# A change to a kernel

A Trainium2 kernel in raw Bass. Each change is traced through the code before it is run; then its result is given, and at the end why.

## The inputs

The reference program's inputs, by name, type and shape:

~~~text
x: float32 [4, 256, 256]
ctx_512: float32 [4, 256, 64]
g_xattn: float32 [1]
g_ffn: float32 [1]
L0_xattn_W0: float32 [8, 64, 32]
L0_xattn_a_self0: float32 [8, 32]
L0_xattn_a_neigh0: float32 [8, 32]
L0_xattn_b0: float32 [8, 32]
L0_xattn_W1: float32 [8, 256, 32]
L0_xattn_a_self1: float32 [8, 32]
L0_xattn_a_neigh1: float32 [8, 32]
L0_xattn_b1: float32 [8, 32]
L0_ffn_Wg1: float32 [8, 256]
L0_ffn_Wg2: float32 [8, 8]
L0_ffn_Wup: float32 [8, 128, 256]
L0_ffn_bup: float32 [8, 128]
L0_ffn_Wdown: float32 [8, 256, 128]
L0_ffn_bdown: float32 [8, 256]
~~~

## The kernel

This version passes the check below. Parts that the changes do not touch are left out, as marked.

~~~python
from contextlib import ExitStack
import numpy as np
import concourse.bass as bass
from concourse import mybir
ALU = mybir.AluOpType
ACT = mybir.ActivationFunctionType
AX = mybir.AxisListType
F32 = mybir.dt.float32
F32R = mybir.dt.float32r
BF16 = mybir.dt.bfloat16
I32 = mybir.dt.int32
U32 = mybir.dt.uint32
P = 128
B, N, D = 4, 256, 256
FIN = 64
H, FO = 8, 32
E, HE = 8, 128
T = B * N
NT = T // P
C = N // P
STEPS = B * E
WARM_MMS = 12
PICK_LAG = 8
DOWN_LAG = PICK_LAG + 3
SILU_SLOTS = PICK_LAG + 2
HID_SLOTS = 4
SCORE_PLACE = (5, 6, 6, 6)
WQ = 4
EQ = E // WQ
KS = 32 + 2 * E
EPS = 1e-5
MASK = 1e10
LRELU = 0.2
PK_B0, PK_GATE, PK_BUP, PK_WG1, PK_WG2 = 0, 2, 4, 12, 28
PK = PK_WG2 + E * E
def build(nc, x, ctx_t, w0, small, w1, bias_2, b0_r, b1_r, wup, wdown, bdown_2, check_w, avec, out):
    with ExitStack() as stack:
        def sb(name, shape, dt=F32):
            return stack.enter_context(nc.sbuf_tensor(name, shape, dt))
        def sem(name):
            return stack.enter_context(nc.semaphore(name))
        x_sb = sb("x_sb", [P, NT, D])
        ctx_sb = sb("ctx_sb", [P, T])
# ... lines 44 to 48 left out
        gates = sb("gates", [P, 2])
        w0_sb = sb("w0_sb", [P, H * FO])
# ... lines 51 to 53 left out
        wdown_sb = sb("wdown_sb", [P, E, D])
        bdown_sb = sb("bdown_sb", [P, D])
# ... lines 56 to 58 left out
        wdown_hi, wdown_lo = sb("wdown_hi", [P, E, D], F32R), sb("wdown_lo", [P, E, D], F32R)
        bdown_parts = sb("bdown_parts", [P, D], F32R)
# ... lines 61 to 66 left out
        pick = sb("pick", [P, E, P], F32R)
        expert_no = sb("expert_no", [P, E])
# ... lines 69 to 78 left out
        xa = sb("xa", [P, NT, D])
# ... lines 80 to 106 left out
        lidx = sb("lidx", [P, NT, 8], U32)
        lidx_f = sb("lidx_f", [P, NT, 8])
        ldiff = sb("ldiff", [P, NT])
        lth = sb("lth", [P, NT])
        prob = sb("prob", [P, 2, NT])
        hit = sb("hit", [P, 2, NT, E])
        score = sb("score", [P, NT, E])
        score_hi = sb("score_hi", [P, NT, E], F32R)
        score_parts = sb("score_parts", [P, NT, 4, 32])
        score_t = sb("score_t", [P, B, N], F32R)
        act_sb = sb("act_sb", [P, SILU_SLOTS, N])
        hid = sb("hid", [P, 2, N])
        hid_hi, hid_lo = sb("hid_hi", [P, HID_SLOTS, N], F32R), sb("hid_lo", [P, HID_SLOTS, N], F32R)
        out_sb = sb("out_sb", [P, NT, D])
        pick_f = out_sb[:, 0:E * P // D, :].rearrange("k a (b n) -> k (a b) n", n=P)
        def slots(t):
            flat = t.rearrange("p b c n -> p (b c n)") if len(t.shape) == 4 else t.rearrange("p a b -> p (a b)")
            return [flat[:, k * C * N:(k + 1) * C * N].rearrange("p (c n) -> p c n", c=C) for k in range(4)]
# ... lines 125 to 136 left out
        att = sb("att", [P, 2, C, H])
        nmax = sb("nmax", [P, C])
        psum_p = sb("psum_p", [P, C])
        rsum = sb("rsum", [P, C])
        bank = stack.enter_context(nc.psum_tensor("bank", [P, 8, 512], F32))
        CHECK_COL = C * P
        TURN, TWICE, FEAT0, FEAT1, GATHER = (2, 2, 2, 7), (0, 0, 6, 7), (6, 7, 4, 6), (1, 3, 1, 3), ((4, 5), (5, 5), (6, 6), (7, 7))
        XT, ROUTE, UP, PICK, DOWN = 0, 2, (4, 5), (1, 3), (6, 7)
        x_in = [sem(f"x_in{b}") for b in range(B)]
        ctx_ld, ctx2_ld, w0_ld, small_ld, w1_ld, bias_ld, wup_ld, wdown_ld, bdown_ld, check_ld = (
            sem(n) for n in ("ctx_ld", "ctx2_ld", "w0_ld", "small_ld", "w1_ld", "bias_ld", "wup_ld", "wdown_ld", "bdown_ld", "check_ld"))
        warm_rdy, warm_mm = sem("warm_rdy"), sem("warm_mm")
        raw_zero, ident_bf_rdy, ident_rdy, pick_raw, pick_rdy, consts_rdy, ones_r_rdy, gates_rdy, bias_zero, bdown_zero, score_zero, ctx_ones, w0_zero = (
            sem(n) for n in ("raw_zero", "ident_bf_rdy", "ident_rdy", "pick_raw", "pick_rdy", "consts_rdy", "ones_r_rdy",
                             "gates_rdy", "bias_zero", "bdown_zero", "score_zero", "ctx_ones", "w0_zero"))
        wup_hi_rdy, wup_lo_rdy = sem("wup_hi_rdy"), sem("wup_lo_rdy")
        wdown_hi_rdy, wdown_lo_rdy, bdown_hi_rdy, bdown_rdy, wg1_hi_rdy, wg1_lo_rdy, bias_hi_rdy, bias_rdy = (
            sem(n) for n in ("wdown_hi_rdy", "wdown_lo_rdy", "bdown_hi_rdy", "bdown_rdy", "wg1_hi_rdy", "wg1_lo_rdy",
                             "bias_hi_rdy", "bias_rdy"))
        top_rdy, onehot_rdy, onehot2_rdy, turn_mm, onehot_t_rdy, onehot_t2_rdy, twice_mm, source0_rdy, source_rdy = (
            sem(n) for n in ("top_rdy", "onehot_rdy", "onehot2_rdy", "turn_mm", "onehot_t_rdy", "onehot_t2_rdy", "twice_mm",
                             "source0_rdy", "source_rdy"))
        feat0_mm, neg0_rdy, exp0_rdy, h1_rdy = (sem(n) for n in ("feat0_mm", "neg0_rdy", "exp0_rdy", "h1_rdy"))
        feat1_mm, neg1_rdy, exp1_rdy, z_rdy, z_hi_rdy, z_lo_rdy, gather_mm, xa_rdy = (
            sem(n) for n in ("feat1_mm", "neg1_rdy", "exp1_rdy", "z_rdy", "z_hi_rdy", "z_lo_rdy", "gather_mm", "xa_rdy"))
# ... lines 162 to 181 left out
        block = stack.enter_context(nc.Block())
        VEC_HEAD = 5
        VEC_LAYER = 4 + H * VEC_HEAD
        VEC_GRAPH = 6 + 2 * VEC_LAYER
        LOGIT_STEPS = 2 + C
        SCORE_STEPS = 9
        FIRST_STEPS = 9
        def pair(b):
            return slice(C * b, C * b + C)
        def act_out(n):
            return act_sb[:, n % SILU_SLOTS, :]
        def down_sums(b, t):
            return bank[:, UP[0], 0:D] if (b, t) == (B - 1, 1) else bank[:, DOWN[b % 2], t * D:(t + 1) * D]
        def turned_bank(b):
            return bank[:, TURN[b], 0:N].bitcast(BF16).rearrange("p (c n) -> p c n", c=C)
        def both(k):
            return bank[:, k, :].rearrange("p (c n) -> p c n", c=C)
        def quarter(q):
            return slice(q * EQ * HE, (q + 1) * EQ * HE), slice(q * EQ, (q + 1) * EQ)
        def on_general(eng, body):
            eng.wait_ge(flag_rdy, 1)
            v = eng.value_load(flag[0:1, 0:1])
            with eng.If(v != 0):
                body()
            with eng.Else():
                eng.wait_ge(flag_rdy, 1)
            eng.wait_ge(flag_rdy, 1)
        @block.sync
        def _(sp):
            def load_x(b):
                sp.dma_start(x_sb[:, pair(b), :], x[b].rearrange("(c p) d -> p c d", p=P)).then_inc(x_in[b], 16)
            load_x(0)
            sp.dma_start(ctx_sb[0:FIN, N:T], ctx_t[:, N:T]).then_inc(ctx2_ld, 16)
            sp.dma_start(w1_sb[:], w1).then_inc(w1_ld, 16)
            sp.wait_ge(bias_zero, 1)
            sp.dma_start(bias_sb[0:33:32, :], bias_2).then_inc(bias_ld, 16)
            load_x(1)
            load_x(2)
            sp.dma_start(small_sb[:], small).then_inc(small_ld, 16)
            load_x(3)
            sp.dma_start(wup_sb[:], wup).then_inc(wup_ld, 16)
            sp.dma_start(wdown_sb[:], wdown).then_inc(wdown_ld, 16)
            sp.wait_ge(bdown_zero, 1)
            sp.dma_start(bdown_sb[0:2 * E, :], bdown_2).then_inc(bdown_ld, 16)
            sp.dma_start(bdown_sb[32:KS, :], bdown_2).then_inc(bdown_ld, 16)
            sp.dma_start(check_sb[:], check_w).then_inc(check_ld, 16)
            sp.dma_start(a_sb[:], avec.rearrange("k h o -> h k o")).then_inc(check_ld, 16)
            def store(run):
                for b in range(B - 1):
                    sp.wait_ge(out_rdy, NT * run + C * (b + 1))
                    sp.dma_start(out[b].rearrange("(c p) d -> p c d", p=P), out_sb[:, pair(b), :]).then_inc(stored, 16)
                for t in range(C):
                    sp.wait_ge(out_rdy, NT * (run + 1) - C + t + 1)
                    sp.dma_start(out[B - 1, t * P:(t + 1) * P, :], out_sb[:, NT - C + t, :]).then_inc(stored, 16)
                sp.wait_ge(stored, 16 * (B - 1 + C) * (run + 1))
            store(0)
            def general():
                sp.dma_start(b_bc[:, 0, :], b0_r.broadcast_to([P, H * FO])).then_inc(g_bc_ld, 16)
                sp.dma_start(b_bc[:, 1, :], b1_r.broadcast_to([P, H * FO])).then_inc(g_bc_ld, 16)
                for k in range(4):
                    sp.dma_start(a_bc[k][:, 0, :], avec[k].rearrange("h o -> (h o)").rearrange("(a n) -> a n", a=1)
                                 .broadcast_to([P, H * FO])).then_inc(g_bc_ld, 16)
                with sp.Fori(0, B) as b:
                    sp.wait_ge(g_xa, b + 1)
                    sp.dma_start(ctxt_b, ctx_t[:, bass.ds(b * N, N)]).then_inc(g_graph_ld, 16)
                store(1)
            on_general(sp, general)
        def row_power(pool, run, b):
            nb = run * B + b
            pool.wait_ge(veps_rdy, 2 * nb + 2)
            nc.gpsimd.tensor_tensor(rstd[:, pair(b)], veps[:, pair(b)], powers[:, 0:C], ALU.pow).then_inc(rstd_rdy, 1)
            pool.wait_ge(rstd_rdy, nb + 1)
            nc.gpsimd.tensor_tensor(shift[:, pair(b)], nmean[:, pair(b)], rstd[:, pair(b)], ALU.mult).then_inc(shift_rdy, 1)
# ... lines 255 to 259 left out
            def link(ins, chained=True):
                done[0] += 1
                ins.then_inc(score_step, 1)
                if chained:
                    pool.wait_ge(score_step, done[0])
# ... lines 265 to 286 left out
        def _(pool):
# ... lines 288 to 301 left out
            nc.gpsimd.iota(expert_no[:], pattern=[[1, E]], base=0, channel_multiplier=0,
                           allow_small_or_imprecise_dtypes=True).then_inc(consts_rdy, 1)
            nc.gpsimd.memset(ones[:], 1.0).then_inc(consts_rdy, 1)
            nc.gpsimd.memset(powers[:, 0:NT], -0.5).then_inc(consts_rdy, 1)
            nc.gpsimd.memset(powers[:, NT:2 * NT], 0.5).then_inc(consts_rdy, 1)
            pool.wait_ge(consts_rdy, 4)
            def rows_onehot(b):
                for t in range(C * b, C * b + C):
                    pool.wait_ge(top_rdy, t + 1)
                    nc.gpsimd.tensor_scalar(onehot[:, t, :], x_sb[:, t, :], top[:, t, 0:1], None,
                                            ALU.is_equal).then_inc(onehot2_rdy, 1)
            rows_onehot(1)
            rows_onehot(2)
            def wup_part(q):
                cols, _ = quarter(q)
                pool.wait_ge(wup_hi_rdy, q + 1)
                nc.gpsimd.tensor_tensor(wup_lo[:, :, cols], wup_sb[:, :, cols], wup_hi[:, :, cols].bitcast(F32),
                                        ALU.subtract).then_inc(wup_lo_rdy, 1)
            def wdown_part(q):
                _, es = quarter(q)
                pool.wait_ge(wdown_hi_rdy, q + 1)
                nc.gpsimd.tensor_tensor(wdown_lo[:, es, :], wdown_sb[:, es, :], wdown_hi[:, es, :].bitcast(F32),
                                        ALU.subtract).then_inc(wdown_lo_rdy, 1)
            wup_part(0)
            row_power(pool, 0, 0)
            rows_onehot(3)
            wup_part(1)
            wup_part(2)
            wup_part(3)
            row_power(pool, 0, 1)
            wdown_part(0)
            wdown_part(1)
            row_power(pool, 0, 2)
            wdown_part(2)
            wdown_part(3)
            row_power(pool, 0, 3)
            scores(pool, 0, 1)
            done = [0]
            def link(ins):
                done[0] += 1
                ins.then_inc(check_step, 1)
                pool.wait_ge(check_step, done[0])
            def tt(o, a, b, op):
                link(nc.gpsimd.tensor_tensor(o, a, b, op))
            def ts(o, a, *rest):
                link(nc.gpsimd.tensor_scalar(o, a, *rest))
# ... lines 348 to 379 left out
            def general():
                for b in range(B):
                    row_power(pool, 1, b)
                for b in range(1, B):
                    scores(pool, 1, b)
            on_general(pool, general)
        def act_xt(act, run, b):
            act.wait_ge(xt_mm, run * B + b + 1)
            nc.scalar.copy(xt_hi[:, b, :, :], both(XT)).then_inc(xt_hi_rdy, 1)
        def act_norm(act, run, b, tiles):
            act.wait_ge(shift_rdy, run * B + b + 1)
            for t in tiles:
                nc.scalar.activation(xn[:, C * b + t, :], xa[:, C * b + t, :], ACT.Identity, bias=shift[:, C * b + t:C * b + t + 1],
                                     scale=rstd[:, C * b + t:C * b + t + 1]).then_inc(xn2_rdy, 1)
        def act_gate(act, run, b):
            act.wait_ge(gate_in_rdy, run * B + b + 1)
            nc.scalar.activation(gate_h[:, pair(b), :], gate_in[:, pair(b), :], ACT.Tanh).then_inc(gate_h_rdy, 1)
        def act_diff(act, run, b):
            act.wait_ge(ldiff_rdy, run * B + b + 1)
            nc.scalar.activation(lth[:, pair(b)], ldiff[:, pair(b)], ACT.Tanh, scale=0.5).then_inc(lth_rdy, 1)
# ... lines 400 to 412 left out
        def act_experts(act, run, extra):
            for i in range(STEPS + PICK_LAG):
                b, e = i // E, i % E
                if i < STEPS:
                    act_silu(act, run, i)
                    if b >= 1 and e == 2:
                        act_gate(act, run, b)
                    if b >= 1 and e == 3:
                        act_diff(act, run, b)
                if i >= PICK_LAG:
                    act_hid(act, run, i - PICK_LAG)
                if e == 2 and b + 1 < B:
                    act_norm(act, run, b + 1, range(C))
                if e == 4 and b + 1 < B:
                    act_xt(act, run, b + 1)
                for step in extra.get(i, ()):
                    step()
                if run == 0 and 12 <= i < 12 + NT:
                    t = i - 12
                    nc.scalar.activation(out_sq(t), x_sb[:, t, :], ACT.Square, accum_out=xsq[:, t:t + 1]).then_inc(xsq_rdy, 1)
        def out_sq(t):
            return h1[:, t // 2, t % 2, :]
        @block.scalar
        def _(act):
            act.dma_start(ctx_sb[0:FIN, 0:N], ctx_t[:, 0:N]).then_inc(ctx_ld, 16)
            act.wait_ge(w0_zero, 1)
            act.dma_start(w0_sb[0:FIN + 1, :], w0).then_inc(w0_ld, 16)
            nc.scalar.preload_act_table(ACT.Exp)
            def bias_part():
                act.wait_ge(bias_ld, 16)
                nc.scalar.copy(bias_parts[:], bias_sb[:]).then_inc(bias_hi_rdy, 1)
            def turned(b):
                act.wait_ge(turn_mm, b + 1)
                nc.scalar.copy(onehot_t[:, b, :, :], turned_bank(b)).then_inc(onehot_t_rdy, 1)
            def source_copy(b):
                act.wait_ge(twice_mm, b + 1)
                nc.scalar.copy(source_r[:, b - 1, :, :], both(TWICE[b])).then_inc(source_rdy, 1)
            def z_part(b):
                act.wait_ge(z_rdy, b + 1)
                nc.scalar.copy(z_hi[:, b - 1, :, :], elu_exp[:, b, :, :]).then_inc(z_hi_rdy, 1)
            def minus0(b):
                act.wait_ge(feat0_mm, b + 1)
                nc.scalar.activation(elu_exp[:, b, :, :], both(FEAT0[b]), ACT.Relu, scale=-1.0).then_inc(neg0_rdy, 1)
            def exp0(b):
                act.wait_ge(neg0_rdy, b + 1)
                nc.scalar.activation(elu_exp[:, b, :, :], elu_exp[:, b, :, :], ACT.Exp, scale=-1.0).then_inc(exp0_rdy, 1)
            def minus1(b):
                act.wait_ge(feat1_mm, b + 1)
                nc.scalar.activation(elu_exp[:, b, :, :], both(FEAT1[b]), ACT.Relu, scale=-1.0).then_inc(neg1_rdy, 1)
            def exp1(b):
                act.wait_ge(neg1_rdy, b + 1)
                nc.scalar.activation(elu_exp[:, b, :, :], elu_exp[:, b, :, :], ACT.Exp, scale=-1.0).then_inc(exp1_rdy, 1)
            def wup_part(q):
                cols, _ = quarter(q)
                act.wait_ge(wup_ld, 16)
                nc.scalar.copy(wup_hi[:, :, cols], wup_sb[:, :, cols]).then_inc(wup_hi_rdy, 1)
            minus0(0)
            exp0(0)
            bias_part()
# ... lines 472 to 492 left out
            wup_part(2)
            minus1(2)
            exp1(2)
            act_gate(act, 0, 0)
            z_part(2)
            minus1(3)
            exp1(3)
            wup_part(3)
            nc.scalar.preload_act_table(ACT.Silu)
            act_diff(act, 0, 0)
            source_copy(3)
            act_experts(act, 0, {0: [lambda: z_part(3)]})
            def general():
                with act.Fori(0, B) as b:
                    act.wait_ge(g_vec, b * VEC_GRAPH + 1)
                    nc.scalar.activation(grstd[:], gve[:], ACT.Sqrt).then_inc(g_sqrt, 1)
                    for l in range(2):
                        act.wait_ge(g_feat_mm, b * 2 + (l + 1))
                        nc.scalar.copy(feat, bank[:, 0, :]).then_inc(g_feat, 1)
                        with act.Fori(0, H) as h:
                            turn = b * (2 * H) + h + (l * H + 1)
                            act.wait_ge(g_max, turn)
                            for c in range(C):
                                nc.scalar.activation(pr[:, c, :], sc2[:, c, :], ACT.Exp, bias=nmax[:, c:c + 1],
                                                     accum_out=psum_p[:, c:c + 1]).then_inc(g_exp, 1)
                            act.wait_ge(g_alpha_mm, turn)
                            nc.scalar.copy(alpha_t, bank[:, 2, :]).then_inc(g_alpha_t, 1)
                        act.wait_ge(g_z, b * 2 + (l + 1))
                        nc.scalar.activation(gneg, gz, ACT.Relu, scale=-1.0).then_inc(g_neg, 1)
                        act.wait_ge(g_neg, b * 2 + (l + 1))
                        nc.scalar.activation(gexp, gneg, ACT.Exp, scale=-1.0).then_inc(g_zexp, 1)
                        if l == 0:
                            act.wait_ge(g_h_mm, b + 1)
                            nc.scalar.copy(gh_t, bank[:, 4, :]).then_inc(g_h_t, 1)
                act_norm(act, 1, 0, (1,))
                act_xt(act, 1, 0)
                act_gate(act, 1, 0)
                act_diff(act, 1, 0)
                act_experts(act, 1, {})
# ... lines 532 to 565 left out
        def pe_peaks_turn(pe):
            pe.wait_ge(peaks_rdy, 1)
            pe.wait_ge(gate_in_rdy, 3)
            nc.tensor.transpose(bank[:, ROUTE, CHECK_COL:CHECK_COL + P], peaks[:], ident[:]).then_inc(peaks_mm, 1)
        def pe_peaks_spread(pe):
            pe.wait_ge(peak_diag_rdy, 1)
            nc.tensor.matmul(bank[:, ROUTE, CHECK_COL:CHECK_COL + 8], ones[:], peak_diag[:, 0:8],
                             start=True, stop=True).then_inc(peaks_all_mm, 1)
        def pe_good_count(pe):
            pe.wait_ge(good_rdy, 1)
            pe.wait_ge(score_t_rdy, B)
            nc.tensor.matmul(bank[:, ROUTE, CHECK_COL:CHECK_COL + NT], ones[:], good[:],
                             start=True, stop=True).then_inc(good_mm, 1)
        def pe_up(pe, run, k):
            n = run * STEPS + k
            b, e = k // E, k % E
            cols = slice(e * HE, (e + 1) * HE)
            if n >= 2:
                pe.wait_ge(silu_rdy, n - 1)
            else:
                pe.wait_ge(xa_rdy, C * (n + 1))
            if n < E and n % EQ == 0:
                pe.wait_ge(wup_lo_rdy, n // EQ + 1)
            if e == 0:
                pe.wait_ge(xt_hi_rdy, run * B + b + 1)
            dst = bank[:, UP[n % 2], 0:N]
            for c in range(C):
# ... lines 593 to 599 left out
        def pe_pick(pe, run, k):
            n = run * STEPS + k
            b, e = k // E, k % E
            if e == 0:
                pe.wait_ge(score_t_rdy, run * B + b + 1)
            if n == 0:
                pe.wait_ge(pick_rdy, 1)
            if n < 2:
                pe.wait_ge(z_rdy, n + 3)
            if n >= 2:
                pe.wait_ge(hid_rdy, n - 1)
            nc.tensor.matmul(bank[:, PICK[n % 2], 0:N], pick[:, e, :], score_t[:, b, :], start=True, stop=True).then_inc(pick_mm, 1)
        def pe_down(pe, run, k):
            n = run * STEPS + k
            b, e = k // E, k % E
            nb = run * B + b
            if n == 0:
                pe.wait_ge(bdown_rdy, 1)
            if n < E and n % EQ == 0:
                pe.wait_ge(wdown_lo_rdy, n // EQ + 1)
# ... lines 620 to 666 left out
        def _(pe):
# ... lines 668 to 706 left out
            def feat1(b, t):
# ... lines 708 to 715 left out
                if (b, t) == (0, 0):
                    pe.wait_ge(ones_r_rdy, 1)
                    pe.wait_ge(bias_rdy, 1)
                mm = nc.tensor.matmul(dst, ones_r[:, 0:P], bias_parts[:], start=False, stop=True)
                if t == C - 1:
                    mm.then_inc(feat1_mm, 1)
            def gather(b):
                if b == 0:
                    pe.wait_ge(h1_rdy, 3)
                if b == 1:
                    pe.wait_ge(xa_rdy, C)
                if b == 0:
                    pe.wait_ge(source0_rdy, 1)
                    pe.wait_ge(z_rdy, 1)
                else:
                    pe.wait_ge(source_rdy, b)
                    pe.wait_ge(z_lo_rdy, b)
# ... lines 733 to 773 left out
            def general():
                with pe.Fori(0, B) as b:
                    for l in range(2):
                        if l == 0:
                            pe.wait_ge(g_graph_ld, b * 16 + 16)
                        else:
                            pe.wait_ge(g_h_t, b + 1)
                        for j in range(C):
                            dst = bank[:, 0, j * D:(j + 1) * D]
                            if l == 0:
                                mm = nc.tensor.matmul(dst, ctxt_b[:, j * P:(j + 1) * P], w0_sb[0:FIN, :], start=True, stop=True)
                            else:
                                for c in range(C):
                                    mm = nc.tensor.matmul(dst, gh_t[:, c, j * P:(j + 1) * P], w1_sb[:, c, :],
                                                          start=(c == 0), stop=(c == C - 1))
                        mm.then_inc(g_feat_mm, 1)
                        with pe.Fori(0, H) as h:
                            turn = b * (2 * H) + h + (l * H + 1)
                            pe.wait_ge(g_diag, turn)
                            for j in range(C):
                                mm = nc.tensor.matmul(bank[:, 1, j * P:(j + 1) * P], ones[:], diag[:, j, :],
                                                      start=True, stop=True)
                            mm.then_inc(g_row_mm, 1)
                            pe.wait_ge(g_alpha, turn * 2)
                            for i in range(C):
                                for j in range(C):
                                    mm = nc.tensor.transpose(bank[:, 2, j * N + i * P:j * N + (i + 1) * P],
                                                             alpha[:, i, j * P:(j + 1) * P], ident[:])
                            mm.then_inc(g_alpha_mm, 1)
                            pe.wait_ge(g_alpha_t, turn)
                            for i in range(C):
                                for j in range(C):
                                    mm = nc.tensor.matmul(bank[:, 3, bass.ds(h * FO + i * D, FO)],
                                                          alpha_t[:, j, i * P:(i + 1) * P],
                                                          feat[:, j, bass.ds(h * FO, FO)],
                                                          start=(j == 0), stop=(j == C - 1))
                            mm.then_inc(g_out_mm, 1)
                        if l == 0:
                            pe.wait_ge(g_h, b * 2 + 1)
                            for i in range(C):
                                for c in range(C):
                                    mm = nc.tensor.transpose(bank[:, 4, c * N + i * P:c * N + (i + 1) * P],
                                                             gh[:, i, c * P:(c + 1) * P], ident[:])
                            mm.then_inc(g_h_mm, 1)
                pe_xt(pe, 1, 0)
                pe_gate(pe, 1, 0)
                pe_experts(pe, 1, {})
            on_general(pe, general)
        def dve_stats(dve, run, b):
            for t in range(C * b, C * b + C):
                if run == 0:
                    dve.wait_ge(xa_rdy, t + 1)
                nc.vector.bn_stats(stat[:, t, :], xa[:, t, :]).then_inc(stat_rdy, 1)
            for t in range(C * b, C * b + C):
                dve.wait_ge(stat_rdy, NT * run + t + 1)
                nc.vector.bn_aggr(mv[:, t, :], stat[:, t, :]).then_inc(mv_rdy, 1)
            dve.wait_ge(mv_rdy, C * (run * B + b + 1))
            nc.vector.tensor_scalar(veps[:, pair(b)], mv[:, pair(b), 1], EPS, None, ALU.add).then_inc(veps_rdy, 1)
            nc.vector.tensor_scalar(nmean[:, pair(b)], mv[:, pair(b), 0], -1.0, None, ALU.mult).then_inc(veps_rdy, 1)
        def dve_norm(dve, run):
            dve.wait_ge(rstd_rdy, run * B + 1)
            nc.vector.tensor_scalar(xn[:, 0, :], xa[:, 0, :], mv[:, 0, 0:1], rstd[:, 0:1],
                                    ALU.subtract, ALU.mult).then_inc(xn_rdy, 1)
        def dve_xt(dve, run, b):
            dve.wait_ge(xt_hi_rdy, run * B + b + 1)
            nc.vector.tensor_tensor(xt_lo[:, b, :, :], both(XT), xt_hi[:, b, :, :].bitcast(F32), ALU.subtract).then_inc(xt_lo_rdy, 1)
        def dve_gate_sum(dve, run, b):
            dve.wait_ge(gate_mm, run * B + b + 1)
            nc.vector.tensor_reduce(gate_in[:, pair(b), :],
                                    bank[:, ROUTE, 0:C * 2 * E].rearrange("p (t k e) -> p t e k", t=C, k=2),
                                    AX.X, ALU.add).then_inc(gate_in_rdy, 1)
        def dve_logits(dve, run, b):
            nb = run * B + b
            r = pair(b)
            done = [nb * LOGIT_STEPS]
            def link(ins, chained=True):
                done[0] += 1
                ins.then_inc(logit_step, 1)
                if chained:
                    dve.wait_ge(logit_step, done[0])
            dve.wait_ge(gate_h_rdy, nb + 1)
            link(nc.vector.tensor_tensor(gate_prod[:],
                                         gate_h[:, r, :].rearrange("p t (a k) -> p t a k", a=1).broadcast_to([P, C, E, E]),
                                         wg2_sb.rearrange("p (a e) k -> p a e k", a=1).broadcast_to([P, C, E, E]), ALU.mult))
            link(nc.vector.tensor_reduce(logits[:, r, :], gate_prod[:], AX.X, ALU.add))
            for t in range(C * b, C * b + C):
                link(nc.vector.max(ltop[:, t, :], logits[:, t, :]), t == C * b + C - 1)
            nc.vector.tensor_tensor(ldiff[:, r], ltop[:, r, 0], ltop[:, r, 1], ALU.subtract).then_inc(ldiff_rdy, 1)
            for t in range(C * b, C * b + C):
                nc.vector.max_index(lidx[:, t, :], ltop[:, t, :], logits[:, t, :]).then_inc(lidx_rdy, 1)
            assert done[0] == (nb + 1) * LOGIT_STEPS
        def dve_route(dve, run):
            r = pair(0)
            done = [run * FIRST_STEPS]
            def link(ins, chained=True):
                done[0] += 1
                ins.then_inc(first_step, 1)
                if chained:
                    dve.wait_ge(first_step, done[0])
            dve.wait_ge(lidx_rdy, C * (run * B + 1))
            link(nc.vector.tensor_copy(lidx_f[:, r, 0:2], lidx[:, r, 0:2]), False)
            dve.wait_ge(lth_rdy, run * B + 1)
            link(nc.vector.tensor_scalar(prob[:, 0, r], lth[:, r], 0.5, 0.5, ALU.mult, ALU.add), False)
            link(nc.vector.tensor_scalar(prob[:, 1, r], lth[:, r], -0.5, 0.5, ALU.mult, ALU.add))
            for k in range(2):
                for t in range(C):
                    link(nc.vector.tensor_scalar(hit[:, k, t, :], expert_no[:], lidx_f[:, t, k:k + 1], prob[:, k, t:t + 1],
                                                 ALU.is_equal, ALU.mult), k == 1 and t == C - 1)
            link(nc.vector.tensor_tensor(score[:, r, :], hit[:, 0, r, :], hit[:, 1, r, :], ALU.add))
            link(nc.vector.tensor_copy(score_hi[:, r, :], score[:, r, :]))
            if run >= 1:
                dve.wait_ge(score_mm, run * B)
            else:
                dve.wait_ge(score_zero, 1)
            hi, whole = (v.rearrange("p t (a e) -> p t a e", a=1).broadcast_to([P, C, 2, E])
                         for v in (score_hi[:, r, :].bitcast(F32), score[:, r, :]))
            nc.vector.tensor_copy(score_parts[:, r, 0:2, 0:E], hi).then_inc(score_rdy, 1)
            nc.vector.tensor_tensor(score_parts[:, r, 0:2, E:2 * E], whole, hi,
                                    ALU.subtract).then_inc(score_rdy, 1)
            assert done[0] == (run + 1) * FIRST_STEPS
        def dve_scores(dve, run, b):
            dve.wait_ge(score_mm, run * B + b + 1)
            nc.vector.tensor_copy(score_t[:, b, :], bank[:, ROUTE, 0:N]).then_inc(score_t_rdy, 1)
# ... lines 897 to 925 left out
        def dve_experts(dve, run, extra):
            for i in range(STEPS + PICK_LAG + 1):
                b, e = i // E, i % E
                if PICK_LAG <= i < STEPS + PICK_LAG:
                    dve_weigh(dve, run, i - PICK_LAG)
                if i > PICK_LAG:
                    dve_weigh_lo(dve, run, i - PICK_LAG - 1)
                if e == 1 and 1 <= b < B:
                    dve_gate_sum(dve, run, b)
                if e == 2 and 1 <= b < B:
                    dve_logits(dve, run, b)
                for step in extra.get(i, ()):
                    step()
                if e == 4 and b >= 2:
                    dve_finish(dve, run, b - 2)
                if b + 1 < B and e == (5 if b else 1):
                    dve_xt(dve, run, b + 1)
                if b < B and e == SCORE_PLACE[b]:
                    dve_scores(dve, run, b)
            dve_finish(dve, run, B - 1)
        @block.vector
        def _(dve):
            nc.vector.memset(warm_in[:].bitcast(F32), 1.0).then_inc(warm_rdy, 1)
            nc.vector.memset(w0_sb[FIN:P, :], 0.0).then_inc(w0_zero, 1)
            nc.vector.memset(bias_sb[:], 0.0).then_inc(bias_zero, 1)
            nc.vector.memset(ctx_sb[FIN:P, :], 1.0).then_inc(ctx_ones, 1)
            nc.vector.memset(ones_r[:].bitcast(F32), 1.0).then_inc(ones_r_rdy, 1)
            nc.vector.memset(bdown_sb[:], 0.0).then_inc(bdown_zero, 1)
            nc.vector.memset(score_parts[:], 0.0).then_inc(score_zero, 1)
            nc.vector.memset(peaks[:], 0.0).then_inc(peaks_part, 1)
            def rows_top(b):
                dve.wait_ge(x_in[b], 16)
                for t in range(C * b, C * b + C):
                    nc.vector.max(top[:, t, :], x_sb[:, t, :]).then_inc(top_rdy, 1)
            def rows_onehot(b):
                for t in range(C * b, C * b + C):
                    dve.wait_ge(top_rdy, t + 1)
                    nc.vector.tensor_scalar(onehot[:, t, :], x_sb[:, t, :], top[:, t, 0:1], None,
                                            ALU.is_equal).then_inc(onehot_rdy, 1)
            def turned(b):
                dve.wait_ge(turn_mm, b + 1)
                nc.vector.tensor_copy(onehot_t[:, b, :, :], turned_bank(b)).then_inc(onehot_t2_rdy, 1)
            def elu0(b):
                dve.wait_ge(exp0_rdy, b + 1)
                nc.vector.scalar_tensor_tensor(out=h1[:, b, :, :], in0=elu_exp[:, b, :, :], scalar=-1.0,
                                               in1=both(FEAT0[b]), op0=ALU.add, op1=ALU.max).then_inc(h1_rdy, 1)
            def elu1(b):
                dve.wait_ge(exp1_rdy, b + 1)
                nc.vector.scalar_tensor_tensor(out=elu_exp[:, b, :, :], in0=elu_exp[:, b, :, :], scalar=-1.0,
                                               in1=both(FEAT1[b]), op0=ALU.add, op1=ALU.max).then_inc(z_rdy, 1)
            def z_low(b):
                dve.wait_ge(z_hi_rdy, b)
                nc.vector.tensor_tensor(z_lo[:, b - 1, :, :], elu_exp[:, b, :, :], z_hi[:, b - 1, :, :].bitcast(F32),
                                        ALU.subtract).then_inc(z_lo_rdy, 1)
            def gated(b):
                if b == 0:
                    dve.wait_ge(gates_rdy, 1)
                for t in range(C):
                    dve.wait_ge(gather_mm, t + 1 if b == 0 else C + b)
                    nc.vector.scalar_tensor_tensor(out=xa[:, C * b + t, :], in0=bank[:, GATHER[b][t], t * D:(t + 1) * D],
                                                   scalar=gates[:, 0:1], in1=x_sb[:, C * b + t, :],
                                                   op0=ALU.mult, op1=ALU.add).then_inc(xa_rdy, 1)
            rows_top(0)
            rows_onehot(0)
            dve.wait_ge(bias_hi_rdy, 1)
            nc.vector.tensor_tensor(bias_parts[32:33, :], bias_sb[32:33, :], bias_parts[32:33, :].bitcast(F32),
                                    ALU.subtract).then_inc(bias_rdy, 1)
            elu0(0)
            rows_top(1)
# ... lines 995 to 1009 left out
            nc.vector.tensor_tensor(wg1_parts[:, :, E:2 * E], wg1_sb, wg1_parts[:, :, 0:E].bitcast(F32),
                                    ALU.subtract).then_inc(wg1_lo_rdy, 1)
            elu1(1)
            dve_xt(dve, 0, 0)
            turned(3)
            z_low(1)
            elu1(2)
            dve_gate_sum(dve, 0, 0)
            z_low(2)
            dve_logits(dve, 0, 0)
            elu1(3)
            gated(1)
            dve_stats(dve, 0, 1)
            dve_route(dve, 0)
            dve.wait_ge(bdown_ld, 32)
            nc.vector.tensor_copy(bdown_parts[:], bdown_sb[:]).then_inc(bdown_hi_rdy, 1)
            def bdown_part():
                dve.wait_ge(bdown_hi_rdy, 1)
                nc.vector.tensor_tensor(bdown_parts[32:KS, :], bdown_sb[32:KS, :], bdown_parts[32:KS, :].bitcast(F32),
                                        ALU.subtract).then_inc(bdown_rdy, 1)
            def wdown_part(q):
                _, es = quarter(q)
                dve.wait_ge(wdown_ld, 16)
                nc.vector.tensor_copy(wdown_hi[:, es, :], wdown_sb[:, es, :]).then_inc(wdown_hi_rdy, 1)
            def pick_copy():
                dve.wait_ge(pick_raw, 2)
                nc.vector.tensor_copy(pick[:], pick_f).then_inc(pick_rdy, 1)
            def check_peaks():
                w0t = check_sb[:, 0:C * FIN].rearrange("p (c k) -> p c k", c=C)
                w1t = check_sb[:, C * FIN:].rearrange("p (c k) -> p c k", c=C)
                dve.wait_ge(check_ld, 32)
                dve.wait_ge(peaks_part, 1)
                nc.vector.tensor_reduce(peaks[0:FIN, 0:1], ctx_sb[0:FIN, :], AX.X, ALU.max, apply_absolute_value=True).then_inc(peaks_part, 1)
                nc.vector.tensor_reduce(colsum[:, 0:2], w0t, AX.X, ALU.add, apply_absolute_value=True).then_inc(peaks_part, 1)
                nc.vector.tensor_reduce(colsum[:, 2:4], w1t, AX.X, ALU.add, apply_absolute_value=True).then_inc(peaks_part, 1)
                nc.vector.tensor_reduce(peaks[0:H, 3:7], a_sb[:], AX.X, ALU.add, apply_absolute_value=True).then_inc(peaks_part, 1)
                nc.vector.tensor_reduce(peaks[:, 7:8], b0_sb, AX.X, ALU.max, apply_absolute_value=True).then_inc(peaks_part, 1)
                dve.wait_ge(peaks_part, 6)
                nc.vector.tensor_reduce(peaks[:, 1:3], colsum[:].rearrange("p (k c) -> p k c", c=2), AX.X, ALU.max
                                        ).then_inc(peaks_rdy, 1)
# ... lines 1050 to 1055 left out
            def check_peaks_all():
                dve.wait_ge(peaks_all_mm, 1)
                nc.vector.tensor_copy(peaks_all[:], bank[:, ROUTE, CHECK_COL:CHECK_COL + 8]).then_inc(peaks_all_rdy, 1)
            def check_flag():
                dve.wait_ge(good_mm, 1)
                nc.vector.tensor_reduce(flag_f[:], bank[:, ROUTE, CHECK_COL:CHECK_COL + NT], AX.X, ALU.min).then_inc(flag_step, 1)
                dve.wait_ge(flag_step, 1)
                nc.vector.tensor_scalar(flag_f[:], flag_f[:], float(P), None, ALU.is_lt).then_inc(flag_step, 1)
                dve.wait_ge(flag_step, 2)
                nc.vector.tensor_copy(flag[:], flag_f[:]).then_inc(flag_rdy, 1)
            dve_experts(dve, 0, {0: [lambda: z_low(3), lambda: wdown_part(0)], 1: [lambda: gated(2), lambda: dve_stats(dve, 0, 2)],
                                 2: [lambda: wdown_part(1)], 3: [pick_copy, bdown_part], 4: [lambda: wdown_part(2)],
                                 5: [lambda: gated(3), lambda: dve_stats(dve, 0, 3)], 6: [lambda: wdown_part(3)], 13: [check_peaks],
                                 2 * E + 3: [check_peak_max], 2 * E + 5: [check_peaks_all], STEPS + 6: [check_flag]})
            def general():
                nc.vector.memset(nmax[:], 0.0).then_inc(g_xa, 1)
                for t in range(NT):
                    nc.vector.bn_stats(xstat[:, t, :], x_sb[:, t, :]).then_inc(g_stat, 1)
                for t in range(NT):
                    dve.wait_ge(g_stat, t + 1)
# ... lines 1076 to 1078 left out
                    def link(ins, base):
                        ins.then_inc(g_vec, 1)
                        dve.wait_ge(g_vec, base)
# ... lines 1082 to 1142 left out
_OUT = ("out", (B, N, D))
def kernel(x, ctx_512, g_xattn, g_ffn, L0_xattn_W0, L0_xattn_a_self0, L0_xattn_a_neigh0, L0_xattn_b0, L0_xattn_W1,
# ... lines 1145 to 1148 left out
    def a(v):
        return np.asarray(v)
    def by_partition(v):
        return v.reshape(-1, P, v.shape[-1]).transpose(1, 0, 2).reshape(P, -1)
    ctx = a(ctx_512).reshape(T, FIN)
    w0 = a(L0_xattn_W0).transpose(1, 0, 2).reshape(FIN, H * FO)
    w1 = a(L0_xattn_W1).transpose(1, 0, 2).reshape(H * FO, H * FO)
    b0 = a(L0_xattn_b0).reshape(1, H * FO)
# ... lines 1157 to 1161 left out
        by_partition(a(L0_ffn_Wg1).T),
        np.broadcast_to(a(L0_ffn_Wg2).reshape(1, E * E), (P, E * E)),
    ], axis=1)
    arrays = {
        "x": a(x),
        "ctx_t": ctx.T,
        "w0": np.concatenate([w0, b0], axis=0),
        "small": small,
        "w1": by_partition(w1),
        "bias_2": np.concatenate([b1, b1], axis=0),
        "b0_r": b0,
        "b1_r": b1,
        "wup": by_partition(a(L0_ffn_Wup).reshape(E * HE, D).T),
# ... lines 1175 to 1181 left out
    for name, v in arrays.items():
        feed[f"in_{name}"] = np.ascontiguousarray(v)
        args.append(nc.dram_tensor(f"in_{name}", v.shape, mybir.dt.from_np(v.dtype), kind="ExternalInput").ap())
    args.append(nc.dram_tensor(_OUT[0], _OUT[1], F32, kind="ExternalOutput").ap())
# ... lines 1186 to 1192 left out
~~~

## The check

Each version is built for the chip and then run in the instruction-level simulator with its race detector on. The run must end, and the outputs must be finite and agree with the reference within bounds. A version can fail by a data race, a semaphore race, a deadlock, NaN or inf, wrong values, a read of memory that it has not written, or a refusal by the build. The simulator fills memory that was never written with NaN and refuses most reads of bytes that still belong to an earlier tile. The race detector takes semaphore waits and drains, with what follows from them, as order. Queue order serves between TensorE's matmuls and transposes, except in the row-tile case below; on another engine it does not order a compute instruction's write after an earlier compute instruction's read, whatever the distance. It also counts as data races, when nothing orders them, two engines on one PSUM bank and 32-partition quadrant, reads included; two matmuls from different row tiles of one tiling mode into one bank and quadrant; and two Pool instructions in which different Q7 cores both read or both write the same 16 partitions, the cores being counted from each operand's start partition. A wait on an engine's compute instruction covers its earlier compute instructions. Most reads of SBUF or PSUM bytes last written under another tensor's name are refused, padding included.

## Change 1, to the kernel above

~~~diff
--- before.py
+++ after.py
@@ -19,12 +19,12 @@
 NT = T // P
 C = N // P
 STEPS = B * E
-WARM_MMS = 12
+WARM_MMS = 10
 PICK_LAG = 8
 DOWN_LAG = PICK_LAG + 3
 SILU_SLOTS = PICK_LAG + 2
 HID_SLOTS = 4
-SCORE_PLACE = (5, 6, 6, 6)
+SCORE_PLACE = (3, 6, 6, 6)
 WQ = 4
 EQ = E // WQ
 KS = 32 + 2 * E
@@ -110,6 +110,7 @@
         lth = sb("lth", [P, NT])
         prob = sb("prob", [P, 2, NT])
         hit = sb("hit", [P, 2, NT, E])
+        same, hit0, prob0 = sb("same", [P, C, 2, E]), sb("hit0", [P, C, 2, E]), sb("prob0", [P, C, 2])
         score = sb("score", [P, NT, E])
         score_hi = sb("score_hi", [P, NT, E], F32R)
         score_parts = sb("score_parts", [P, NT, 4, 32])
@@ -140,15 +141,15 @@
         rsum = sb("rsum", [P, C])
         bank = stack.enter_context(nc.psum_tensor("bank", [P, 8, 512], F32))
         CHECK_COL = C * P
-        TURN, TWICE, FEAT0, FEAT1, GATHER = (2, 2, 2, 7), (0, 0, 6, 7), (6, 7, 4, 6), (1, 3, 1, 3), ((4, 5), (5, 5), (6, 6), (7, 7))
+        TURN, TWICE, FEAT0, FEAT1, GATHER = (2, 2, 2, 7), (0, 0, 6, 7), (6, 7, 4, 6), (1, 3, 1, 3), ((4, 5), (1, 1), (6, 6), (7, 7))
         XT, ROUTE, UP, PICK, DOWN = 0, 2, (4, 5), (1, 3), (6, 7)
         x_in = [sem(f"x_in{b}") for b in range(B)]
         ctx_ld, ctx2_ld, w0_ld, small_ld, w1_ld, bias_ld, wup_ld, wdown_ld, bdown_ld, check_ld = (
             sem(n) for n in ("ctx_ld", "ctx2_ld", "w0_ld", "small_ld", "w1_ld", "bias_ld", "wup_ld", "wdown_ld", "bdown_ld", "check_ld"))
         warm_rdy, warm_mm = sem("warm_rdy"), sem("warm_mm")
-        raw_zero, ident_bf_rdy, ident_rdy, pick_raw, pick_rdy, consts_rdy, ones_r_rdy, gates_rdy, bias_zero, bdown_zero, score_zero, ctx_ones, w0_zero = (
+        raw_zero, ident_bf_rdy, ident_rdy, pick_raw, pick_rdy, consts_rdy, ones_r_rdy, gates_rdy, bias_zero, bdown_zero, score_zero, ctx_ones = (
             sem(n) for n in ("raw_zero", "ident_bf_rdy", "ident_rdy", "pick_raw", "pick_rdy", "consts_rdy", "ones_r_rdy",
-                             "gates_rdy", "bias_zero", "bdown_zero", "score_zero", "ctx_ones", "w0_zero"))
+                             "gates_rdy", "bias_zero", "bdown_zero", "score_zero", "ctx_ones"))
         wup_hi_rdy, wup_lo_rdy = sem("wup_hi_rdy"), sem("wup_lo_rdy")
         wdown_hi_rdy, wdown_lo_rdy, bdown_hi_rdy, bdown_rdy, wg1_hi_rdy, wg1_lo_rdy, bias_hi_rdy, bias_rdy = (
             sem(n) for n in ("wdown_hi_rdy", "wdown_lo_rdy", "bdown_hi_rdy", "bdown_rdy", "wg1_hi_rdy", "wg1_lo_rdy",
@@ -185,7 +186,7 @@
         VEC_GRAPH = 6 + 2 * VEC_LAYER
         LOGIT_STEPS = 2 + C
         SCORE_STEPS = 9
-        FIRST_STEPS = 9
+        FIRST_STEPS = 7
         def pair(b):
             return slice(C * b, C * b + C)
         def act_out(n):
@@ -210,12 +211,12 @@
         def _(sp):
             def load_x(b):
                 sp.dma_start(x_sb[:, pair(b), :], x[b].rearrange("(c p) d -> p c d", p=P)).then_inc(x_in[b], 16)
+            sp.dma_start(w0_sb[:], w0).then_inc(w0_ld, 16)
             load_x(0)
-            sp.dma_start(ctx_sb[0:FIN, N:T], ctx_t[:, N:T]).then_inc(ctx2_ld, 16)
             sp.dma_start(w1_sb[:], w1).then_inc(w1_ld, 16)
+            load_x(1)
             sp.wait_ge(bias_zero, 1)
             sp.dma_start(bias_sb[0:33:32, :], bias_2).then_inc(bias_ld, 16)
-            load_x(1)
             load_x(2)
             sp.dma_start(small_sb[:], small).then_inc(small_ld, 16)
             load_x(3)
@@ -310,6 +311,8 @@
                     pool.wait_ge(top_rdy, t + 1)
                     nc.gpsimd.tensor_scalar(onehot[:, t, :], x_sb[:, t, :], top[:, t, 0:1], None,
                                             ALU.is_equal).then_inc(onehot2_rdy, 1)
+            pool.wait_ge(pick_raw, 2)
+            nc.gpsimd.tensor_copy(pick[:], pick_f).then_inc(pick_rdy, 1)
             rows_onehot(1)
             rows_onehot(2)
             def wup_part(q):
@@ -327,11 +330,17 @@
             rows_onehot(3)
             wup_part(1)
             wup_part(2)
+            row_power(pool, 0, 1)
             wup_part(3)
-            row_power(pool, 0, 1)
             wdown_part(0)
             wdown_part(1)
             row_power(pool, 0, 2)
+            pool.wait_ge(bdown_ld, 32)
+            nc.gpsimd.tensor_copy(bdown_parts[:], bdown_sb[:]).then_inc(bdown_hi_rdy, 1)
+            pool.wait_ge(bdown_hi_rdy, 1)
+            nc.gpsimd.tensor_tensor(bdown_parts[32:KS, :], bdown_sb[32:KS, :], bdown_parts[32:KS, :].bitcast(F32),
+                                    ALU.subtract).then_inc(bdown_rdy, 1)
+            pool.wait_ge(bdown_rdy, 1)
             wdown_part(2)
             wdown_part(3)
             row_power(pool, 0, 3)
@@ -435,8 +444,7 @@
         @block.scalar
         def _(act):
             act.dma_start(ctx_sb[0:FIN, 0:N], ctx_t[:, 0:N]).then_inc(ctx_ld, 16)
-            act.wait_ge(w0_zero, 1)
-            act.dma_start(w0_sb[0:FIN + 1, :], w0).then_inc(w0_ld, 16)
+            act.dma_start(ctx_sb[0:FIN, N:T], ctx_t[:, N:T]).then_inc(ctx2_ld, 16)
             nc.scalar.preload_act_table(ACT.Exp)
             def bias_part():
                 act.wait_ge(bias_ld, 16)
@@ -462,6 +470,10 @@
             def exp1(b):
                 act.wait_ge(neg1_rdy, b + 1)
                 nc.scalar.activation(elu_exp[:, b, :, :], elu_exp[:, b, :, :], ACT.Exp, scale=-1.0).then_inc(exp1_rdy, 1)
+            def wdown_part(q):
+                _, es = quarter(q)
+                act.wait_ge(wdown_ld, 16)
+                nc.scalar.copy(wdown_hi[:, es, :], wdown_sb[:, es, :]).then_inc(wdown_hi_rdy, 1)
             def wup_part(q):
                 cols, _ = quarter(q)
                 act.wait_ge(wup_ld, 16)
@@ -496,12 +508,12 @@
             act_gate(act, 0, 0)
             z_part(2)
             minus1(3)
+            act_diff(act, 0, 0)
             exp1(3)
+            nc.scalar.preload_act_table(ACT.Silu)
             wup_part(3)
-            nc.scalar.preload_act_table(ACT.Silu)
-            act_diff(act, 0, 0)
-            source_copy(3)
-            act_experts(act, 0, {0: [lambda: z_part(3)]})
+            act_experts(act, 0, {0: [lambda: source_copy(3), lambda: z_part(3)], 1: [lambda: wdown_part(0)],
+                                 3: [lambda: wdown_part(1)], 5: [lambda: wdown_part(2)], 7: [lambda: wdown_part(3)]})
             def general():
                 with act.Fori(0, B) as b:
                     act.wait_ge(g_vec, b * VEC_GRAPH + 1)
@@ -583,7 +595,7 @@
             if n >= 2:
                 pe.wait_ge(silu_rdy, n - 1)
             else:
-                pe.wait_ge(xa_rdy, C * (n + 1))
+                pe.wait_ge(xa_rdy, n + 1)
             if n < E and n % EQ == 0:
                 pe.wait_ge(wup_lo_rdy, n // EQ + 1)
             if e == 0:
@@ -604,8 +616,10 @@
                 pe.wait_ge(score_t_rdy, run * B + b + 1)
             if n == 0:
                 pe.wait_ge(pick_rdy, 1)
-            if n < 2:
-                pe.wait_ge(z_rdy, n + 3)
+            if n == 0:
+                pe.wait_ge(xa_rdy, 2 * C)
+            if n == 1:
+                pe.wait_ge(z_rdy, B)
             if n >= 2:
                 pe.wait_ge(hid_rdy, n - 1)
             nc.tensor.matmul(bank[:, PICK[n % 2], 0:N], pick[:, e, :], score_t[:, b, :], start=True, stop=True).then_inc(pick_mm, 1)
@@ -723,7 +737,7 @@
                 if b == 0:
                     pe.wait_ge(h1_rdy, 3)
                 if b == 1:
-                    pe.wait_ge(xa_rdy, C)
+                    pe.wait_ge(z_rdy, 3)
                 if b == 0:
                     pe.wait_ge(source0_rdy, 1)
                     pe.wait_ge(z_rdy, 1)
@@ -871,15 +885,17 @@
                 if chained:
                     dve.wait_ge(first_step, done[0])
             dve.wait_ge(lidx_rdy, C * (run * B + 1))
-            link(nc.vector.tensor_copy(lidx_f[:, r, 0:2], lidx[:, r, 0:2]), False)
+            link(nc.vector.tensor_copy(lidx_f[:, r, 0:2], lidx[:, r, 0:2]))
+            link(nc.vector.tensor_tensor(same[:],
+                                         expert_no[:].rearrange("p (t a e) -> p t a e", t=1, a=1).broadcast_to([P, C, 2, E]),
+                                         lidx_f[:, r, 0:2].rearrange("p t (k a) -> p t k a", a=1).broadcast_to([P, C, 2, E]),
+                                         ALU.is_equal), False)
             dve.wait_ge(lth_rdy, run * B + 1)
-            link(nc.vector.tensor_scalar(prob[:, 0, r], lth[:, r], 0.5, 0.5, ALU.mult, ALU.add), False)
-            link(nc.vector.tensor_scalar(prob[:, 1, r], lth[:, r], -0.5, 0.5, ALU.mult, ALU.add))
-            for k in range(2):
-                for t in range(C):
-                    link(nc.vector.tensor_scalar(hit[:, k, t, :], expert_no[:], lidx_f[:, t, k:k + 1], prob[:, k, t:t + 1],
-                                                 ALU.is_equal, ALU.mult), k == 1 and t == C - 1)
-            link(nc.vector.tensor_tensor(score[:, r, :], hit[:, 0, r, :], hit[:, 1, r, :], ALU.add))
+            link(nc.vector.tensor_scalar(prob0[:, :, 0], lth[:, r], 0.5, 0.5, ALU.mult, ALU.add), False)
+            link(nc.vector.tensor_scalar(prob0[:, :, 1], lth[:, r], -0.5, 0.5, ALU.mult, ALU.add))
+            link(nc.vector.tensor_tensor(hit0[:], same[:],
+                                         prob0[:].rearrange("p t (k a) -> p t k a", a=1).broadcast_to([P, C, 2, E]), ALU.mult))
+            link(nc.vector.tensor_tensor(score[:, r, :], hit0[:, :, 0, :], hit0[:, :, 1, :], ALU.add))
             link(nc.vector.tensor_copy(score_hi[:, r, :], score[:, r, :]))
             if run >= 1:
                 dve.wait_ge(score_mm, run * B)
@@ -946,9 +962,8 @@
         @block.vector
         def _(dve):
             nc.vector.memset(warm_in[:].bitcast(F32), 1.0).then_inc(warm_rdy, 1)
-            nc.vector.memset(w0_sb[FIN:P, :], 0.0).then_inc(w0_zero, 1)
+            nc.vector.memset(ctx_sb[FIN:P, :], 1.0).then_inc(ctx_ones, 1)
             nc.vector.memset(bias_sb[:], 0.0).then_inc(bias_zero, 1)
-            nc.vector.memset(ctx_sb[FIN:P, :], 1.0).then_inc(ctx_ones, 1)
             nc.vector.memset(ones_r[:].bitcast(F32), 1.0).then_inc(ones_r_rdy, 1)
             nc.vector.memset(bdown_sb[:], 0.0).then_inc(bdown_zero, 1)
             nc.vector.memset(score_parts[:], 0.0).then_inc(score_zero, 1)
@@ -980,8 +995,13 @@
             def gated(b):
                 if b == 0:
                     dve.wait_ge(gates_rdy, 1)
+                if b > 0:
+                    dve.wait_ge(gather_mm, C + b)
+                    nc.vector.scalar_tensor_tensor(out=xa[:, pair(b), :], in0=both(GATHER[b][0]), scalar=gates[:, 0:1],
+                                                   in1=x_sb[:, pair(b), :], op0=ALU.mult, op1=ALU.add).then_inc(xa_rdy, C)
+                    return
                 for t in range(C):
-                    dve.wait_ge(gather_mm, t + 1 if b == 0 else C + b)
+                    dve.wait_ge(gather_mm, t + 1)
                     nc.vector.scalar_tensor_tensor(out=xa[:, C * b + t, :], in0=bank[:, GATHER[b][t], t * D:(t + 1) * D],
                                                    scalar=gates[:, 0:1], in1=x_sb[:, C * b + t, :],
                                                    op0=ALU.mult, op1=ALU.add).then_inc(xa_rdy, 1)
@@ -1015,25 +1035,12 @@
             z_low(1)
             elu1(2)
             dve_gate_sum(dve, 0, 0)
+            dve_logits(dve, 0, 0)
             z_low(2)
-            dve_logits(dve, 0, 0)
+            dve_route(dve, 0)
             elu1(3)
             gated(1)
             dve_stats(dve, 0, 1)
-            dve_route(dve, 0)
-            dve.wait_ge(bdown_ld, 32)
-            nc.vector.tensor_copy(bdown_parts[:], bdown_sb[:]).then_inc(bdown_hi_rdy, 1)
-            def bdown_part():
-                dve.wait_ge(bdown_hi_rdy, 1)
-                nc.vector.tensor_tensor(bdown_parts[32:KS, :], bdown_sb[32:KS, :], bdown_parts[32:KS, :].bitcast(F32),
-                                        ALU.subtract).then_inc(bdown_rdy, 1)
-            def wdown_part(q):
-                _, es = quarter(q)
-                dve.wait_ge(wdown_ld, 16)
-                nc.vector.tensor_copy(wdown_hi[:, es, :], wdown_sb[:, es, :]).then_inc(wdown_hi_rdy, 1)
-            def pick_copy():
-                dve.wait_ge(pick_raw, 2)
-                nc.vector.tensor_copy(pick[:], pick_f).then_inc(pick_rdy, 1)
             def check_peaks():
                 w0t = check_sb[:, 0:C * FIN].rearrange("p (c k) -> p c k", c=C)
                 w1t = check_sb[:, C * FIN:].rearrange("p (c k) -> p c k", c=C)
@@ -1063,9 +1070,8 @@
                 nc.vector.tensor_scalar(flag_f[:], flag_f[:], float(P), None, ALU.is_lt).then_inc(flag_step, 1)
                 dve.wait_ge(flag_step, 2)
                 nc.vector.tensor_copy(flag[:], flag_f[:]).then_inc(flag_rdy, 1)
-            dve_experts(dve, 0, {0: [lambda: z_low(3), lambda: wdown_part(0)], 1: [lambda: gated(2), lambda: dve_stats(dve, 0, 2)],
-                                 2: [lambda: wdown_part(1)], 3: [pick_copy, bdown_part], 4: [lambda: wdown_part(2)],
-                                 5: [lambda: gated(3), lambda: dve_stats(dve, 0, 3)], 6: [lambda: wdown_part(3)], 13: [check_peaks],
+            dve_experts(dve, 0, {0: [lambda: gated(2), lambda: dve_stats(dve, 0, 2)], 1: [lambda: z_low(3)],
+                                 5: [lambda: gated(3), lambda: dve_stats(dve, 0, 3)], 13: [check_peaks],
                                  2 * E + 3: [check_peak_max], 2 * E + 5: [check_peaks_all], STEPS + 6: [check_flag]})
             def general():
                 nc.vector.memset(nmax[:], 0.0).then_inc(g_xa, 1)
@@ -1165,7 +1171,7 @@
     arrays = {
         "x": a(x),
         "ctx_t": ctx.T,
-        "w0": np.concatenate([w0, b0], axis=0),
+        "w0": np.concatenate([w0, b0, np.zeros((P - FIN - 1, H * FO), np.float32)], axis=0),
         "small": small,
         "w1": by_partition(w1),
         "bias_2": np.concatenate([b1, b1], axis=0),
~~~

### Trace

1. The hunks, in order.
- `WARM_MMS` becomes 10; `SCORE_PLACE[0]` becomes 3.
- New SBUF tensors `same`, `hit0` (128 B per partition each) and `prob0` (16 B).
- `GATHER[1]` moves from bank 5 to bank 1; `w0_zero` goes; `FIRST_STEPS` becomes 7.
- SP: `w0` is loaded to all 128 partitions, `load_x(1)` moves before the `bias_zero` wait, and the second ctx load goes to ACT.
- Pool: the pick copy, an earlier `row_power(0, 1)`, and both bdown operations.
- ACT: `wdown_part` in steps 1, 3, 5, 7; `act_diff(0)` before `exp1(3)`; `source_copy(3)` in step 0.
- PE: `pe_up` waits `xa_rdy` n+1; `pe_pick` waits `xa_rdy` 4 and `z_rdy` 4; `gather(1)` waits `z_rdy` 3.
- DVE: a rewritten `dve_route`, no w0 memset, one `gated` instruction for b>0, a new order, moved extras.
- Host: 63 zero rows on w0.

2. Loading w0: 64 + 1 + 63 = 128 rows by 256, matching `w0_sb[:]`. The DMA writes every byte, so the removed memset leaves no hole and `w0_zero` has no printed user left. `ctx_sb[FIN:P, :]` (memset) and `ctx_sb[0:FIN, ...]` (DMA) are disjoint partitions. Moving `load_x(1)` past the bias wait is safe because `x_sb` is unrelated to `bias_sb`.

3. Bank 1 for `gather(1)`: who used it before? `FEAT1[0]` and `FEAT1[2]`. The last reader of `FEAT1[2]` is `elu1(2)`, which posts `z_rdy` 3 after `exp1_rdy`, itself after ACT's `minus1(2)` read. `pe.wait_ge(z_rdy, 3)` therefore orders both readers before the write. Could it deadlock? `elu1(2)` needs `feat1(2)`, so PE must issue that before `gather(1)`. That PE order is in omitted lines and is not guessed. DVE's printed order, `z_low(1)` then `elu1(2)`, does not prevent the wait from being met.

4. Who takes bank 1 next? `pe_pick` at n=0. It waits `xa_rdy` 4, and the fourth count comes from `gated(1)`, which reads bank 1. Pick n=1 uses bank 3, last read by `elu1(3)`, count `z_rdy` 4 = B. Both banks are ordered.

5. Banks 4 and 5 for `pe_up`: `gather(0)` uses (4, 5), and `gated(0)` posts one count per tile. n=0 waits 1 (bank 4), n=1 waits 2 (bank 5). With `gather(1)` gone from bank 5, nothing more is needed, and the old `xa_rdy` wait of `gather(1)` protected only bank 5.

6. Merged `gated(b)`: `both(k)` is [128, 2, 256]; `xa[:, pair(b), :]` and `x_sb[:, pair(b), :]` match. One tensor input is in PSUM, so VectorE can take it. Counts run 1, 2, 4, 6, 8; `dve_stats` waits 3 and 4 for b=1, both reached by the jump after completion. Is an increment of 2 legal? The Trainium skill lists compute semaphores as incrementing by 1. That is a summary rule, and the printed lines show no other engine increment above 1, so this remains a residual risk of H. `then_inc` takes the amount as an argument, and the increment belongs to one completed instruction, so no order is lost.

7. `dve_route` counts: copy 1, same 2, two prob operations 3 and 4, hit0 5, score 6, score_hi 7; the assertion agrees with 7. `same` reads `lidx_f` after the chained wait on 1. `hit0` follows a wait on 4, which covers `same` and both halves of `prob0`. Each operand is [128, 2, 2, 8] with three free dimensions, as `gate_prod` already uses on this instruction. `hit0[:, :, 0, :]` plus `[:, :, 1, :]` gives the same sum as before: indicator times probability, only regrouped. All three names are fully written before being read. Is `expert_no` ordered before DVE? Pool waits `consts_rdy` 4 before `row_power`, and `dve_norm` waits `rstd_rdy`; its call is omitted, but x normalisation for batch 0 precedes `dve_xt(0, 0)`.

8. DVE/ACT cycle around route: DVE runs `elu1(2)`, gate sum, logits, `z_low(2)`, route. ACT runs `act_gate(0)`, `z_part(2)`, `minus1(3)`, `act_diff(0)`, `exp1(3)`. Logits need `act_gate`, whose input is posted; `z_low(2)` needs `z_part(2)`, which needs only `z_rdy` 3. Route needs `act_diff`, which follows `minus1(3)`; that needs `feat1(3)` into bank 3, whose earlier consumer `elu1(1)` is past. Then `exp1(3)` releases `elu1(3)`. No cycle appears. Tanh sits with Exp in one set, per the Trainium skill's table-set page.

9. ACT step 0: `act_silu(0)`, then `source_copy(3)`, then `z_part(3)`. Does `up(0)` come after a `gather(3)` on PE? `gather(3)` needs `z_lo_rdy` 3, hence `z_part(3)`, which already stood after `act_silu(0)`; so delaying `source_copy(3)` adds no new kind of dependence there.

10. DVE experts: step 0 `gated(2)` needs `gather_mm` 4, with `z_low(2)` already done; `gather(2)` does not need `z_low(3)`. Step 1 has `z_low(3)`, then `dve_xt(1)`, which waits for ACT step 4. ACT's `act_norm(1)` at step 2 needs `row_power(1)`, now after `wup_part(2)`, whose `wup_hi` count 3 precedes. n=6 needs `wup_lo` 4, Pool's next item, fed before the experts. Scores at step 3 are ahead only of `gated(3)` and stats(3) (step 5) in the early stretch; the PE placement of the score is omitted.

11. Pool bdown: the copy writes partitions 32–47 with core 2, while the subtract starting at 32 counts core 0 for them. The wait `bdown_hi_rdy` 1 separates them, and `bdown_rdy` 1 separates the subtract from `wdown_part(2)`. `bdown_ld` 32 covers both loads. The copy before it is likewise closed by `bdown_hi_rdy` 1, which covers the earlier Pool instructions too.

12. Pick on Pool: `pick_raw` 2 is waited, and `pick_f` aliases `out_sb` batches 0 and 1. A later writer of `out_sb` must follow the copy: pick matmuls wait `pick_rdy`, and the finished sums come from down matmuls behind them; the exact finish wait is omitted. F32R output from Pool is already used by `wup_lo`.

13. wdown on ACT: `wdown_ld` is waited, and `wdown_hi_rdy` counts 1 to 4 come from ACT alone. Pool's part 0 and part 1 need steps 1 and 3; `row_power(2)` is needed at ACT step 10, `row_power(3)` at step 18. Parts 2 and 3 need steps 5 and 7. PE down starts 11 steps late and waits `bdown_rdy`. No backward dependence forms.

14. Weighing: no certain fault was found. The riskiest new access is `gather(1)` overwriting bank 1, closed by `pe.wait_ge(z_rdy, 3)` and, for the next write, by `pe.wait_ge(xa_rdy, 2 * C)`. Residual doubt lies in the increment of 2 and in the unseen PE order, where a hang would come from `gather(1)` standing before `feat1(2)`. The forecast is that the version should pass.

Verdict before the run: it passes the check (chance of passing: 82 in 100).

### Result

The version passed the check. It also gave the right result on a Trainium2 chip.

## Why change 1 passed

A near version failed with a data race:

~~~text
RaceCondition: Serialization hazard (Pool instruction with Q7 core 0 reading SBUF partitions 32-47 then Pool instruction with Q7 core 2 reading SBUF partitions 32-47): the earlier instruction is Pool instruction #37 and engine Pool is only synchronized with Pool instructions through #36 when the current instruction issues; two Q7 cores both reading, or both writing, the same 16 SBUF partitions at the same time can corrupt data and hang the Pool engine (seen on trn2 hardware). Make the Pool engine wait for the earlier instruction's completion before it issues the current one.
Earlier instruction:
[cut]
~~~

From that version to this one:

~~~diff
--- before.py
+++ after.py
@@ -341,4 +341,5 @@
             nc.gpsimd.tensor_tensor(bdown_parts[32:KS, :], bdown_sb[32:KS, :], bdown_parts[32:KS, :].bitcast(F32),
                                     ALU.subtract).then_inc(bdown_rdy, 1)
+            pool.wait_ge(bdown_rdy, 1)
             wdown_part(2)
             wdown_part(3)
~~~

The easiest break is on Pool, where this change puts the bdown work that Vector did before. `KS` is 32 + 2 * 8 = 48, so the subtract on `bdown_parts[32:KS, :]` covers partitions 32 to 47. Q7 cores are counted from the operand's start: core 0 serves those partitions there, while in `wdown_part(2)`, whose operands start at partition 0, core 2 serves them.

The only wait inside `wdown_part(2)` is `pool.wait_ge(wdown_hi_rdy, q + 1)`. Its counts come from Scalar's `wdown_part`, whose only wait is on `wdown_ld`, and none of Scalar's earlier waits rests on the subtract, so it says nothing about the subtract. The added `pool.wait_ge(bdown_rdy, 1)` holds Pool until the subtract is complete.

The near version lacks just that line. Its message names core 0 and then core 2 reading partitions 32-47, with Pool synchronized only through #36 when #37 is the earlier instruction. It does not name the tensors, but the added wait stands between the subtract, whose operands start at partition 32, and `wdown_part(2)`, the next Pool work, and that wait alone removes the fault; so the pair is these two. On the other side, `pool.wait_ge(bdown_hi_rdy, 1)` separates the full-height copy (core 2) from the subtract (core 0).

The rule on two cores comes from the message. The Trainium skill's GPSIMD page adds that consecutive Pool instructions are no barrier between cores. In the kernel before the change both bdown operations ran on Vector, so no Pool core worked on them.

The trace in hindsight. The forecast was right. Step 11 decided it: it gave core 2 to the copy, core 0 to the subtract, and named both waits that separate the neighbours.



The pass and the chip run settle step 6's doubt for this kernel: `then_inc(xa_rdy, C)` adds 2, although the Trainium skill's key constraints say compute semaphores increment by 1. They also show that the unseen PE order in steps 3 and 14 does not hang.

Steps 3, 7, 10, 12 and 14 leaned in part on left-out lines: the PE order, the call of `dve_norm`, the score placement on PE and the wait in `dve_finish`. Each step said so.

To carry over. When work on a partition slice that does not start at 0 moves to Pool, check that a wait on completion or an explicit drain separates it from both its Pool neighbours where different cores both read or both write the same 16 partitions, even when the buffers are unrelated.
